# A change to a kernel

A Trainium2 kernel in raw Bass. Each change is traced through the code before it is run; then its result is given, and at the end why.

## The inputs

From the reference program:

~~~python
kernel_name = 'mk_adj_preln_d1_adj_r2_1bc152'
_drawn_inputs = setup_inputs
def setup_inputs(seed: int=0):
    np.random.seed(seed)
    _w = jnp.asarray
    def _rec_inputs():
        import jax
        import jax.numpy as jnp
        _gk = jax.random.key(seed)
        x = -0.0002928 + 1 * jax.random.normal(jax.random.fold_in(_gk, 1), (4096, 256), jnp.float32)
        _w = (1.0 + jnp.arange(4096, dtype=jnp.float32)) ** (-0.5)
        _w = _w / _w.mean()
        _pij = jnp.clip(0.00195312 * _w[:, None] * _w[None, :], 0.0, 1.0)
        _a = jax.random.uniform(jax.random.fold_in(_gk, 2), (4096, 4096)) < _pij
        _a = jnp.logical_or(_a, jnp.swapaxes(_a, -1, -2))
        _a = jnp.logical_or(_a, jnp.eye(4096, dtype=bool))
        _af = _a.astype(jnp.float32)
        _af = _af * jax.random.uniform(jax.random.fold_in(_gk, 3), (4096, 4096), jnp.float32, 0.05, 5.41998)
        adj = _af
        return (x, adj)
    x, adj = _rec_inputs()
    def _L0_gnn_setup():
        import jax, jax.numpy as jnp
        import numpy as np
        N = 4096
        D = 256
        key = jax.random.key(seed)
        ks = jax.random.split(key, 6)
        s = 1.0 / np.sqrt(D)
        return {'x': jax.random.normal(ks[0], (N, D), jnp.float32), 'spatial_encoding': jax.random.normal(ks[1], (N, N), jnp.float32), 'edge_encoding': jax.random.normal(ks[2], (N, N), jnp.float32), 'Wq': jax.random.normal(ks[3], (D, D), jnp.float32) * s, 'bq': jnp.zeros((D,), jnp.float32), 'Wk': jax.random.normal(ks[4], (D, D), jnp.float32) * s, 'bk': jnp.zeros((D,), jnp.float32), 'Wv': jax.random.normal(ks[5], (D, D), jnp.float32) * s, 'bv': jnp.zeros((D,), jnp.float32)}
    _L0_gnn_all = _L0_gnn_setup()
    _L0_gnn_in = {k: v for k, v in _L0_gnn_all.items() if k in ('Wq', 'bq', 'Wk', 'bk', 'Wv', 'bv')}
    del _L0_gnn_all
    return {'x': x, 'adj': adj, 'L0_gnn_Wq': _L0_gnn_in['Wq'], 'L0_gnn_bq': _L0_gnn_in['bq'], 'L0_gnn_Wk': _L0_gnn_in['Wk'], 'L0_gnn_bk': _L0_gnn_in['bk'], 'L0_gnn_Wv': _L0_gnn_in['Wv'], 'L0_gnn_bv': _L0_gnn_in['bv']}
def setup_inputs(seed=0):
    import zlib
    import numpy as np
    out = dict(_drawn_inputs(seed))
    spreads = {'L0_gnn_bq': (0.0, 0.71), 'L0_gnn_bk': (0.0, 0.8), 'L0_gnn_bv': (0.0, 0.1)}
    factors = {}
    for name, (base, spread) in spreads.items():
        noise = np.random.default_rng([zlib.crc32(name.encode()), seed]).standard_normal(out[name].shape)
        drawn = base * np.exp(spread * noise) if base else spread * noise
        out[name] = jnp.asarray(drawn.astype(out[name].dtype))
    for name, factor in factors.items():
        out[name] = (out[name] * factor).astype(out[name].dtype)
    return out
~~~

## The kernel

This version passes the check below. Parts that the changes do not touch are left out, as marked.

~~~python
import concourse.bass as bass
from concourse import mybir
from contextlib import ExitStack
def graph_attention_kernel(nc, x_groups, adj_units, w_pack, b_pack, bv, out):
    f32 = mybir.dt.float32
    f32r = mybir.dt.float32r
    ALU = mybir.AluOpType
    ACT = mybir.ActivationFunctionType
    AX = mybir.AxisListType
    P = 128
    D = 256
    DB = D // P
    GROUPS, _, GT, _ = x_groups.shape
    TILES = GROUPS * GT
    BLOCKS, UNITS = adj_units.shape[0], adj_units.shape[1]
    QB = adj_units.shape[4]
    QS = QB // P
    KT = adj_units.shape[3]
    BANK = KT * QB
    STEPS = BLOCKS * UNITS
    LAG = UNITS + 6
    HOLD = (STEPS - 5,)
    WARM = 16
    Q1_GROUP = 3
    SPLIT_PARTS = 4
    PARTS = GROUPS + 1
    XB = 3
    RING = 23
    PB = 3
    FIRST = UNITS
    EPS = 1e-5
    QSCALE = 0.5 * float(D) ** -0.5
    WB = 2 * DB * D + DB * D
    VW = D + 2
    ctx = ExitStack()
    with ctx:
        def sb(name, shape, dt=f32, within=ctx):
            return within.enter_context(nc.sbuf_tensor(name, shape, dt))
        def sem(name):
            return ctx.enter_context(nc.semaphore(name))
# ... lines 41 to 43 left out
        G = sb("G", [P, 2, DB, D], f32r)
# ... lines 45 to 51 left out
        row_terms = sb("row_terms", [P, TILES])
        query_bias = sb("query_bias", [P, DB])
        term_bias = sb("term_bias", [P, 1])
        inv_sum = sb("inv_sum", [P, QS])
        ring_a = sb("ring_a", [P, FIRST, BANK])
        with ExitStack() as early:
            wqk = sb("wqk", [P, 2, 2, DB, D], f32r, early)
            w_all = sb("w_all", [P, WB], f32, early)
        with ExitStack() as later:
            x_third = sb("x_third", [P, GT, D], f32, later)
            sb("between", [P, 3, BANK], f32, later)
            v_full = sb("v_full", [P, 2, 2, D], f32, later)
        ring_b = sb("ring_b", [P, RING - FIRST, BANK])
        with ExitStack() as prelude:
            x_pair = sb("x_pair", [P, 2, GT, D], f32, prelude)
            wv_T = sb("wv_T", [P, 2, DB, VW], f32r, prelude)
            stats = sb("stats", [P, GT, 6], f32, prelude)
            mean_var = sb("mean_var", [P, XB, GT, 2], f32, prelude)
            var_eps = sb("var_eps", [P, GT], f32, prelude)
            minus_mean = sb("minus_mean", [P, GT], f32, prelude)
# ... lines 72 to 74 left out
            bias_cols = sb("bias_cols", [P, 3 * DB], f32, prelude)
# ... lines 76 to 80 left out
        ps = ctx.enter_context(nc.psum_tensor("ps", [P, 8, BANK], f32))
        S_BANK, E_BANK, O_BANK, A_BANK, X_BANK = 0, 2, 4, 6, 7
        HT_BANK, V_BANKS = 2, (4, 6)
        wqk_nat = w_all[:, 0:2 * DB * D].rearrange("p (w o i) -> p w o i", w=2, o=DB)
        wv_nat = w_all[:, 2 * DB * D:WB].rearrange("p (i o) -> p i o", i=DB)
        bq_col = bias_cols[:, 0:DB]
        bk_pair = bias_cols[:, DB:3 * DB].rearrange("p (k n) -> p k n", k=DB)
        def slot(s):
            n = s % RING
            return ring_a[:, n, :] if n < FIRST else ring_b[:, n - FIRST, :]
        def slot_tiles(s):
            return slot(s).rearrange("p (k q) -> p k q", k=KT)
        def rows(g):
            return x_third[:, :, :] if g % XB == 2 else x_pair[:, g % XB]
        def part_of(p):
            if p < 2:
                return 0, range(p * GT // 2, (p + 1) * GT // 2)
            return p - 1, range(GT)
        def v_bank(g, pair):
            return V_BANKS[0 if g == GROUPS - 1 else pair]
        def o_bank(b):
            return S_BANK if b == BLOCKS - 1 else O_BANK
        def due(s):
            return None if s in HOLD else s - LAG - sum(h < s for h in HOLD)
        def bank_tiles(n):
            return ps[:, n, :].rearrange("p (k q) -> p k q", k=KT)
        s_w = [sem(f"w{c}_loaded") for c in "qk"]
        s_wv = sem("wv_biases_loaded")
        s_bv = sem("bv_loaded")
        s_bc = sem("bias_columns_loaded")
        s_x0 = [sem(f"x_half_loaded{i}") for i in range(2)]
        s_x = [sem(f"x_rows_loaded{b}") for b in range(XB)]
        s_adj = [sem(f"adj_loaded{n}") for n in range(RING)]
        s_xr = sem("x_res_loaded")
        s_out = sem("out_stored")
        s_zero = sem("ident_zeroed")
        s_ident = sem("ident_made")
        s_const = sem("constants_made")
        s_nhi = sem("wq_wk_hi_written")
        s_nlo = sem("wq_wk_lo_written")
        s_whi = sem("wv_hi_written")
        s_wlo = sem("wv_lo_written")
        s_bb = sem("bias_products_ready")
        s_g = sem("G_done")
        s_ghi = sem("G_hi_written")
        s_glo = sem("G_lo_written")
        s_bmm = sem("wk_bq_done")
        s_umm = sem("wq_bk_done")
        s_qb = sem("query_bias_written")
        s_bqk = sem("bq_bk_done")
        s_term = sem("term_bias_written")
        s_uhi = sem("wq_bk_hi_written")
        s_ulo = sem("wq_bk_lo_written")
        s_stat = sem("bn_stats_done")
# ... lines 135 to 140 left out
        s_norm2 = sem("two_x_tiles_normalized")
        s_vfull = sem("v_copied")
        s_ht = sem("h_transposed")
        s_hhi = sem("h_hi_written")
        s_hlo = sem("h_lo_written")
# ... lines 146 to 150 left out
        s_qlo = sem("q_lo_written")
# ... lines 152 to 173 left out
        def _(sp):
            def load_adj(s):
                if s >= RING:
                    sp.wait_ge(s_exp, s - RING + 1)
                sp.dma_start(slot(s), adj_units[s // UNITS, s % UNITS].rearrange("p k q -> p (k q)"))\
                    .then_inc(s_adj[s % RING], 16)
            def load_x(g):
                if g == 2:
                    sp.wait_ge(s_g, 1)
                if g >= XB:
                    sp.wait_ge(s_ht, DB * (g - XB + 2))
                sp.dma_start(rows(g), x_groups[g]).then_inc(s_x[g % XB], 16)
            def load_x_res(b):
                if b > 0:
                    sp.wait_ge(s_out, 16 * b)
                sp.dma_start(x_res[:, :, :], x_groups[b * QS // GT, :, b * QS % GT:b * QS % GT + QS])\
                    .then_inc(s_xr, 16)
            def store(b):
                sp.wait_ge(s_fin, b + 1)
                sp.dma_start(out[b], x_res[:, :, :]).then_inc(s_out, 16)
            for i in range(2):
                at = slice(i * GT // 2, (i + 1) * GT // 2)
                if i == 1:
                    sp.wait_ge(s_x0[0], 16)
                sp.dma_start(rows(0)[:, at], x_groups[0, :, at]).then_inc(s_x0[i], 16)
            sp.dma_start(w_all[:, 2 * DB * D:], w_pack[:, 2 * DB * D:WB]).then_inc(s_wv, 16)
            load_x(1)
            sp.dma_start(bv_rows[:, :], bass.AP(bv.tensor, 0, [[0, P], [1, D]])).then_inc(s_bv, 16)
            for s in range(2):
                load_adj(s)
            for g in range(2, GROUPS):
                load_x(g)
                load_adj(2 * g - 2)
                load_adj(2 * g - 1)
            for s in range(2 * GROUPS - 2, FIRST):
                load_adj(s)
            sp.wait_ge(s_glo, 1)
            sp.wait_ge(s_umm, 1)
            sp.wait_ge(s_ht, DB * (GROUPS - 1))
            for s in range(FIRST, RING - 2):
                load_adj(s)
            sp.wait_ge(s_vlo, 2 * GROUPS)
            for s in range(RING - 2, RING):
                load_adj(s)
            for s in range(RING, STEPS + UNITS):
                if s < STEPS:
                    load_adj(s)
                b, u = (s - RING) // UNITS, (s - RING) % UNITS
                if b >= 1 and u == 2:
                    store(b - 1)
                if u == 4:
                    if b == 0:
                        sp.wait_ge(s_vmm, TILES // 2)
                    load_x_res(b)
            for i in range(QS):
                sp.wait_ge((s_last, s_fin)[i], (1, BLOCKS)[i])
                sp.dma_start(out[BLOCKS - 1, :, i], x_res[:, i]).then_inc(s_out, 16)
            sp.wait_ge(s_out, 16 * (BLOCKS - 1 + QS))
        @block.gpsimd
        def _(pool):
            nc.gpsimd.memset(ident[:, :], 0.0).then_inc(s_zero, 1)
            pool.wait_ge(s_zero, 1)
            nc.gpsimd.affine_select(out=ident[:, :], in_=ident[:, :], compare_op=ALU.not_equal, fill=1.0,
                                    base=0, pattern=[[-1, P]], channel_multiplier=1).then_inc(s_ident, 1)
            nc.gpsimd.memset(minus_half[:, :], -0.5)
            nc.gpsimd.memset(ones[:, :], 1.0)
            nc.gpsimd.memset(v[:, :, D:VW].bitcast(f32), 1.0).then_inc(s_const, 1)
            pool.wait_ge(s_const, 1)
            def make_rstd(p):
                g, tiles = part_of(p)
                at = slice(tiles[0], tiles[-1] + 1)
                pool.wait_ge(s_ve, p + 1)
                nc.gpsimd.tensor_tensor(rstd[:, g % XB, at], var_eps[:, at], minus_half[:, at], ALU.pow)\
                    .then_inc(s_rstd, 1)
                if p > 0:
                    pool.wait_ge(s_off, p)
                nc.gpsimd.tensor_scalar(minus_mean[:, at], mean_var[:, g % XB, at, 0], -1.0, 0.0, ALU.mult, ALU.add)\
                    .then_inc(s_mm, 1)
                pool.wait_ge(s_mm, p + 1)
                pool.wait_ge(s_rstd, p + 1)
                nc.gpsimd.tensor_tensor(offset[:, g % XB, at], minus_mean[:, at], rstd[:, g % XB, at], ALU.mult)\
                    .then_inc(s_off, 1)
            def v_lo(g, pair):
                pool.wait_ge(s_vhi, 2 * g + pair + 1)
                t = GT * g + 2 * pair
                nc.gpsimd.tensor_tensor(v[:, t:t + 2, VW:VW + D], v_full[:, pair], v[:, t:t + 2, 0:D].bitcast(f32),
                                        ALU.subtract).then_inc(s_vlo, 1)
            for p in range(XB + 1):
                make_rstd(p)
            pool.wait_ge(s_norm2, 3)
            for g in range(GROUPS):
                v_lo(g, 0)
                v_lo(g, 1)
                if g + XB < GROUPS:
                    make_rstd(g + XB + 1)
            pool.wait_ge(s_bv, 16)
            for w in range(STEPS):
                b, u = w // UNITS, w % UNITS
                if u == 0:
                    pool.wait_ge(s_m, b + 1)
                m = m_row[:, b % 2].rearrange("p (one q) -> p one q", one=1).broadcast_to([P, KT, QB])
                nc.gpsimd.tensor_tensor(slot_tiles(w), slot_tiles(w), m, ALU.subtract).then_inc(s_sub, 1)
                if u == UNITS - 4:
                    pool.wait_ge(s_xr, 16 * (b + 1))
                    at = bv_rows[:, :].rearrange("p (one d) -> p one d", one=1).broadcast_to([P, QS, D])
                    nc.gpsimd.tensor_tensor(x_res[:, :, :], x_res[:, :, :], at, ALU.add).then_inc(s_xb, 1)
        @block.tensor
        def _(pe):
            pe.wait_ge(s_ident, 1)
            for _ in range(WARM):
                nc.tensor.transpose(ps[:, X_BANK, 0:P], ident[:, :], ident[:, :])
            def transpose_h(p):
                g, tiles = part_of(p)
                if p != 1 and p < SPLIT_PARTS:
                    pe.wait_ge(s_norm2, max(p, 1))
                if p > 0:
                    pe.wait_ge(s_norm, p)
                    pe.wait_ge(s_hlo, p)
                for ib in range(DB):
                    for j in tiles:
                        last = nc.tensor.transpose(ps[:, HT_BANK + ib, j * P:(j + 1) * P],
                                                   rows(g)[:, j, ib * P:(ib + 1) * P], ident[:, :])
                    last.then_inc(s_ht, 1)
            def split_product(dst, lhs, rhs):
                n = 0
                for ib in range(DB):
                    for a, c in ((0, 0), (0, 1), (1, 0)):
                        last = nc.tensor.matmul(dst, lhs(a, ib), rhs(c, ib), start=(n == 0), stop=(n == 3 * DB - 1))
                        n += 1
                return last
            def multiply_weights():
                pe.wait_ge(s_nhi, 2)
                for a, c in ((0, 0), (1, 0), (0, 1)):
                    if (a, c) != (0, 0):
                        pe.wait_ge(s_nlo, a + 2 * c)
                    for m in range(DB):
                        for ob in range(DB):
                            last = nc.tensor.matmul(ps[:, V_BANKS[1] + m, 0:D], wqk[:, 0, a, ob, m * P:(m + 1) * P],
                                                    wqk[:, 1, c, ob, :], start=(a + c + ob == 0),
                                                    stop=(c == 1 and ob == DB - 1))
                last.then_inc(s_g, 1)
            def multiply_biases():
                pe.wait_ge(s_bc, 16)
                for m in range(DB):
                    for ob in range(DB):
                        last = nc.tensor.matmul(ps[:, V_BANKS[0], 2 * DB + m:2 * DB + m + 1],
                                         wqk_nat[:, 1, ob, m * P:(m + 1) * P],
                                         bq_col[:, ob:ob + 1], start=(ob == 0), stop=(ob == DB - 1))
                last.then_inc(s_bmm, 1)
            def multiply_key_bias():
                for m in range(DB):
                    for ob in range(DB):
                        last = nc.tensor.matmul(ps[:, V_BANKS[0] + 1, 2 * m:2 * m + 2],
                                                wqk_nat[:, 0, ob, m * P:(m + 1) * P],
                                                bk_pair[:, ob, :], start=(ob == 0), stop=(ob == DB - 1))
                last.then_inc(s_umm, 1)
            def multiply_bias_pair():
                pe.wait_ge(s_bb, 1)
                pe.wait_ge(s_const, 1)
                for ob in range(DB):
                    last = nc.tensor.matmul(ps[:, V_BANKS[1], 0:1], ones[:, :],
                                            bias_products[:, ob:ob + 1], start=(ob == 0), stop=(ob == DB - 1))
                last.then_inc(s_bqk, 1)
            def project_q(b):
                if b >= 2:
                    pe.wait_ge(s_red, b - 1)
                for ob in range(DB):
                    for n, (a, c, ib) in enumerate((a, c, ib) for a, c in ((0, 0), (1, 0), (0, 1)) for ib in range(DB)):
                        if b == 0 and c == 1:
                            pe.wait_ge(s_hlo, 1)
                        last = nc.tensor.matmul(ps[:, X_BANK, ob * QB:(ob + 1) * QB],
                                                G[:, a, ib, ob * P:(ob + 1) * P], hT[:, c, ib, b * QB:(b + 1) * QB],
                                                start=(n == 0), stop=(n == 3 * DB - 1))
                last.then_inc(s_qmm, 1)
            def project_v(g, pair):
                if g > 0:
                    pe.wait_ge(s_vhi, 2 * g + pair if v_bank(g, pair) != V_BANKS[pair] else 2 * (g - 1) + pair + 1)
                for n in range(2):
                    t = GT * g + 2 * pair + n
                    last = split_product(ps[:, v_bank(g, pair) + n, 0:VW],
                                         lambda a, ib: hT[:, a, ib, t * P:(t + 1) * P],
                                         lambda c, ib: wv_T[:, c, ib, :])
                last.then_inc(s_vmm, 1)
            def scores(s):
                b, u = s // UNITS, s % UNITS
                if u == 0:
                    pe.wait_ge(s_qlo, b + 1)
                if s >= 2:
                    pe.wait_ge(s_add, s - 1)
                for k in range(KT):
                    at = (KT * u + k) * P
                    last = split_product(ps[:, S_BANK + s % 2, k * QB:(k + 1) * QB],
                                         lambda a, ib: hT[:, a, ib, at:at + P],
                                         lambda c, ib: qhl[:, b % 2, c, ib, :])
                last.then_inc(s_score, 1)
            def turn_max(b):
                pe.wait_ge(s_cols, b + 1)
                if b == 0:
                    pe.wait_ge(s_vhi, 2 * GROUPS - 2)
                if b + 1 < BLOCKS:
                    pe.wait_ge(s_qlo, b + 2)
                for i in range(QS):
                    last = nc.tensor.transpose(ps[:, X_BANK, i * P:(i + 1) * P], max_rows[:, i, :],
                                               ident[:, :])
                last.then_inc(s_turn, 1)
            def spread_max(b):
                pe.wait_ge(s_rows, b + 1)
                for i in range(QS):
                    last = nc.tensor.transpose(ps[:, X_BANK, i * P:(i + 1) * P], max_rows[:, i, :], ident[:, :])
                last.then_inc(s_bcast, 1)
            def weigh_values(w):
                b, u = w // UNITS, w % UNITS
                if w == 0:
                    pe.wait_ge(s_vlo, 2 * GROUPS)
                if u == 0 and b == BLOCKS - 1:
                    pe.wait_ge(s_add, STEPS)
                elif u == 0 and b > 0:
                    pe.wait_ge(s_fin, b)
                pe.wait_ge(s_plo, w + 1)
                for i in range(QS):
                    for k in range(KT):
                        n = KT * u + k
                        hi = p_hi[:, w % PB, k, i * P:(i + 1) * P]
                        lo = p_lo[:, w % PB, k, i * P:(i + 1) * P]
                        at = o_bank(b) + i
                        nc.tensor.matmul(ps[:, at, 0:VW], hi, v[:, n, 0:VW], start=(n == 0), stop=False)
                        nc.tensor.matmul(ps[:, at, 0:D], hi, v[:, n, VW:VW + D], start=False, stop=False)
                        last = nc.tensor.matmul(ps[:, at, 0:VW], lo, v[:, n, 0:VW], start=False,
                                                stop=(n == TILES - 1))
                    if w == STEPS - 1 and i == 0:
                        last.then_inc(s_half, 1)
                last.then_inc(s_pv, 1)
            multiply_weights()
            transpose_h(0)
            multiply_biases()
            pe.wait_ge(s_hhi, 1)
            pe.wait_ge(s_glo, 1)
            project_q(0)
            multiply_key_bias()
            multiply_bias_pair()
            transpose_h(1)
            pe.wait_ge(s_ulo, 1)
            project_v(0, 0)
            scores(0)
            transpose_h(2)
            pe.wait_ge(s_term, 1)
            project_v(0, 1)
            scores(1)
            for g in range(1, GROUPS):
                if 1 < g < GROUPS - 1:
                    transpose_h(g + 2)
                pe.wait_ge(s_hlo, g + 2)
                project_v(g, 0)
                if g == 1:
                    transpose_h(g + 2)
                scores(2 * g)
                if g == Q1_GROUP:
                    pe.wait_ge(s_vhi, 2 * g)
                    project_q(1)
                    scores(2 * g + 1)
                    pe.wait_ge(s_qlo, 2)
                    project_v(g, 1)
                elif g + 1 < GROUPS:
                    project_v(g, 1)
                    scores(2 * g + 1)
            scores(FIRST - 1)
            for s in range(FIRST, STEPS + LAG + len(HOLD)):
                b, u = s // UNITS, s % UNITS
                if s < STEPS:
                    scores(s)
                if s == FIRST:
                    project_v(GROUPS - 1, 1)
                if u == 0 and b <= BLOCKS:
                    turn_max(b - 1)
                if u == 1 and b <= BLOCKS:
                    spread_max(b - 1)
                if u == UNITS // 2 and b + 1 < BLOCKS:
                    project_q(b + 1)
                if s not in HOLD and due(s) >= 0:
                    weigh_values(due(s))
        @block.scalar
        def _(act):
            for w in range(2):
                nc.scalar.dma_start(w_all[:, w * DB * D:(w + 1) * DB * D], w_pack[:, w * DB * D:(w + 1) * DB * D])\
                    .then_inc(s_w[w], 16)
            nc.scalar.dma_start(bias_cols[:, :], b_pack).then_inc(s_bc, 16)
            for w in range(2):
                act.wait_ge(s_w[w], 16)
                nc.scalar.copy(wqk[:, w, 0], wqk_nat[:, w]).then_inc(s_nhi, 1)
            def h_hi(p):
                g, tiles = part_of(p)
                act.wait_ge(s_ht, DB * p + DB)
                nc.scalar.activation(hT[:, 0, :, (g * GT + tiles[0]) * P:(g * GT + tiles[-1] + 1) * P],
                                     ps[:, HT_BANK:HT_BANK + DB, tiles[0] * P:(tiles[-1] + 1) * P],
                                     ACT.Relu).then_inc(s_hhi, 1)
            def normalize(p):
                g, tiles = part_of(p)
                if 1 < p < SPLIT_PARTS:
                    tiles = tiles[GT // 2:]
                act.wait_ge(s_off, p + 1)
                for j in tiles:
                    last = nc.scalar.activation(rows(g)[:, j], rows(g)[:, j], ACT.Identity,
                                                bias=offset[:, g % XB, j:j + 1], scale=rstd[:, g % XB, j:j + 1])
                last.then_inc(s_norm, 1)
            def q_hi(b):
                act.wait_ge(s_qmm, b + 1)
                if b >= 2:
                    act.wait_ge(s_score, UNITS * (b - 1))
                for ob in range(DB):
                    nc.scalar.activation(qhl[:, b % 2, 0, ob, :], ps[:, X_BANK, ob * QB:(ob + 1) * QB], ACT.Identity,
                                         bias=query_bias[:, ob:ob + 1]).then_inc(s_qhi, 1)
            def v_hi(g, pair):
                act.wait_ge(s_vmm, 2 * g + pair + 1)
                if g > 0:
                    act.wait_ge(s_vlo, 2 * (g - 1) + pair + 1)
                t = GT * g + 2 * pair
                at = ps[:, v_bank(g, pair):v_bank(g, pair) + 2, :]
                nc.scalar.copy(v_full[:, pair], at[:, :, 0:D])
                nc.scalar.copy(v[:, t:t + 2, 0:D], at[:, :, 0:D])
                nc.scalar.activation(row_terms[:, t:t + 2], at[:, :, D], ACT.Identity, bias=term_bias[:, :],
                                     scale=QSCALE).then_inc(s_vhi, 1)
            act.wait_ge(s_wv, 16)
            nc.scalar.copy(wv_T[:, 0, :, 0:D], wv_nat).then_inc(s_whi, 1)
            act.wait_ge(s_g, 1)
            nc.scalar.mul(G[:, 0], ps[:, V_BANKS[1]:V_BANKS[1] + DB, 0:D], QSCALE).then_inc(s_ghi, 1)
            h_hi(0)
            act.wait_ge(s_bmm, 1)
            nc.scalar.mul(query_bias[:, :], ps[:, V_BANKS[0], 2 * DB:3 * DB], QSCALE).then_inc(s_qb, 1)
            normalize(1)
            act.wait_ge(s_qb, 1)
            q_hi(0)
            act.wait_ge(s_umm, 1)
            nc.scalar.copy(wv_T[:, 0, :, D:VW], ps[:, V_BANKS[0] + 1, 0:2 * DB].rearrange("p (i n) -> p i n", n=2))\
                .then_inc(s_uhi, 1)
            act.wait_ge(s_bqk, 1)
            nc.scalar.mul(term_bias[:, :], ps[:, V_BANKS[1], 0:1], QSCALE).then_inc(s_term, 1)
            h_hi(1)
            normalize(2)
            act.wait_ge(s_wlo, 1)
            act.wait_ge(s_term, 1)
            v_hi(0, 0)
            h_hi(2)
# ... lines 516 to 526 left out
            def exponential(w):
                act.wait_ge(s_sub, w + 1)
                if w >= 2:
                    act.wait_ge(s_plo, w - 1)
                nc.scalar.activation(ps[:, E_BANK + w % 2, :], slot(w), ACT.Exp, scale=2.0).then_inc(s_exp, 1)
            def write_p_hi(w):
                act.wait_ge(s_exp, w + 1)
                if w >= PB:
                    act.wait_ge(s_pv, w - PB + 1)
                nc.scalar.copy(p_hi[:, w % PB], bank_tiles(E_BANK + w % 2)).then_inc(s_phi, 1)
            def keep_max(b):
                act.wait_ge(s_bcast, b + 1)
                nc.scalar.copy(m_row[:, b % 2], ps[:, X_BANK, 0:QB]).then_inc(s_m, 1)
            for s in range(FIRST, STEPS + LAG + len(HOLD)):
                b, u = s // UNITS, s % UNITS
# ... lines 542 to 550 left out
        def _(dve):
            def tile_stats(g, j):
                if g == 0:
                    dve.wait_ge(s_x0[j * 2 // GT], 16)
                elif j == 0:
                    dve.wait_ge(s_mv, g + 1)
                    dve.wait_ge(s_x[g % XB], 16 * (g // XB + (1 if g % XB else 0)))
                nc.vector.bn_stats(stats[:, j], rows(g)[:, j]).then_inc(s_stat, 1)
            def part_stats(p):
                g, tiles = part_of(p)
                dve.wait_ge(s_stat, GT * g + tiles[-1] + 1)
                for j in tiles:
                    last = nc.vector.bn_aggr(mean_var[:, g % XB, j], stats[:, j])
                last.then_inc(s_mv, 1)
                dve.wait_ge(s_mv, p + 1)
                if p > 1:
                    dve.wait_ge(s_rstd, p)
                at = slice(tiles[0], tiles[-1] + 1)
                nc.vector.tensor_scalar(var_eps[:, at], mean_var[:, g % XB, at, 1], EPS, 1.0, ALU.add, ALU.mult)\
                    .then_inc(s_ve, 1)
            def normalize(p):
                g, tiles = part_of(p)
                dve.wait_ge(s_rstd, p + 1)
                for j in tiles[:GT // 2]:
                    last = nc.vector.tensor_scalar(rows(g)[:, j], rows(g)[:, j], mean_var[:, g % XB, j, 0:1],
                                                   rstd[:, g % XB, j:j + 1], ALU.subtract, ALU.mult)
                last.then_inc(s_norm2, 1)
            def h_lo(p):
                g, tiles = part_of(p)
                dve.wait_ge(s_hhi, p + 1)
                hi, lo = (hT[:, a, :, (g * GT + tiles[0]) * P:(g * GT + tiles[-1] + 1) * P] for a in range(2))
                nc.vector.scalar_tensor_tensor(lo, ps[:, HT_BANK:HT_BANK + DB, tiles[0] * P:(tiles[-1] + 1) * P], 0.0,
                                               hi.bitcast(f32), ALU.max, ALU.subtract).then_inc(s_hlo, 1)
            def q_lo(b):
                dve.wait_ge(s_qhi, DB * b + DB)
                for ob in range(DB):
                    last = nc.vector.scalar_tensor_tensor(qhl[:, b % 2, 1, ob, :],
                                                          ps[:, X_BANK, ob * QB:(ob + 1) * QB],
                                                          query_bias[:, ob:ob + 1], qhl[:, b % 2, 0, ob, :].bitcast(f32),
                                                          ALU.add, ALU.subtract)
                last.then_inc(s_qlo, 1)
            def add_adj(s):
                dve.wait_ge(s_score, s + 1)
                dve.wait_ge(s_adj[s % RING], 16 * (s // RING + 1))
                nc.vector.tensor_tensor(slot(s), ps[:, S_BANK + s % 2, :], slot(s), ALU.add).then_inc(s_add, 1)
            def running_max(s):
                b, u = s // UNITS, s % UNITS
                if u == 0:
                    return
                dve.wait_ge(s_add, s + 1)
                kept = acc[:, :] if b == 0 else ps[:, A_BANK, :]
                first = slot(s - 1) if u == 1 else kept
                to = acc[:, :] if u == UNITS - 1 else kept
                last = nc.vector.tensor_tensor(to, first, slot(s), ALU.max)
                if u == UNITS - 1:
                    last.then_inc(s_acc, 1)
                    dve.wait_ge(s_acc, b + 1)
                    if b > 0:
                        dve.wait_ge(s_bcast, b)
                    halves = acc[:, :].rearrange("p (k i n) -> p k i n", k=KT, i=QS)
                    nc.vector.tensor_tensor(max_rows[:, :, :], halves[:, 0], halves[:, 1], ALU.max)\
                        .then_inc(s_cols, 1)
            def reduce_max(b):
                dve.wait_ge(s_turn, b + 1)
                nc.vector.tensor_reduce(out=row_max[:, :], in_=ps[:, X_BANK, 0:QB].rearrange("p (i k) -> p i k", i=QS),
                                        axis=AX.X, op=ALU.max).then_inc(s_red, 1)
                term = row_terms[:, QS * b:QS * b + QS]
                dve.wait_ge(s_red, b + 1)
                nc.vector.tensor_tensor(row_shift[:, :], row_max[:, :], term, ALU.add).then_inc(s_shift, 1)
                dve.wait_ge(s_shift, b + 1)
                wide = [a.rearrange("p (i one) -> p i one", one=1).broadcast_to([P, QS, P])
                        for a in (row_shift[:, :], term)]
                nc.vector.tensor_tensor(max_rows[:, :, :], wide[0], wide[1], ALU.subtract).then_inc(s_rows, 1)
            def write_p_lo(w):
                dve.wait_ge(s_phi, w + 1)
                nc.vector.tensor_tensor(p_lo[:, w % PB], bank_tiles(E_BANK + w % 2), p_hi[:, w % PB].bitcast(f32),
                                        ALU.subtract).then_inc(s_plo, 1)
            def finish(b):
                dve.wait_ge(s_pv, UNITS * (b + 1))
                nc.vector.reciprocal(inv_sum[:, :], ps[:, O_BANK:O_BANK + QS, D]).then_inc(s_inv, 1)
                dve.wait_ge(s_inv, b + 1)
                dve.wait_ge(s_xb, b + 1)
                for i in range(QS):
                    last = nc.vector.scalar_tensor_tensor(x_res[:, i], ps[:, O_BANK + i, 0:D], inv_sum[:, i:i + 1],
                                                          x_res[:, i], ALU.mult, ALU.add)
                last.then_inc(s_fin, 1)
            def finish_last():
                dve.wait_ge(s_xb, BLOCKS)
                for i in range(QS):
                    dve.wait_ge((s_half, s_pv)[i], (1, STEPS)[i])
                    at = o_bank(BLOCKS - 1) + i
                    nc.vector.reciprocal(inv_sum[:, i:i + 1], ps[:, at, D:D + 1]).then_inc(s_inv, 1)
                    dve.wait_ge(s_inv, BLOCKS + i)
                    nc.vector.scalar_tensor_tensor(x_res[:, i], ps[:, at, 0:D], inv_sum[:, i:i + 1], x_res[:, i],
                                                   ALU.mult, ALU.add).then_inc((s_last, s_fin)[i], 1)
            for j in range(GT // 2):
                tile_stats(0, j)
            part_stats(0)
            for w in range(2):
                dve.wait_ge(s_nhi, w + 1)
                nc.vector.tensor_tensor(wqk[:, w, 1], wqk_nat[:, w], wqk[:, w, 0].bitcast(f32),
                                        ALU.subtract).then_inc(s_nlo, 1)
            dve.wait_ge(s_bc, 16)
            nc.vector.tensor_tensor(bias_products[:, :], bq_col, bk_pair[:, :, 0], ALU.mult).then_inc(s_bb, 1)
            normalize(0)
            for j in range(GT // 2, GT):
                tile_stats(0, j)
            part_stats(1)
            dve.wait_ge(s_ghi, 1)
            nc.vector.scalar_tensor_tensor(G[:, 1], ps[:, V_BANKS[1]:V_BANKS[1] + DB, 0:D], QSCALE,
                                           G[:, 0].bitcast(f32), ALU.mult, ALU.subtract).then_inc(s_glo, 1)
            h_lo(0)
            for j in range(GT):
                tile_stats(1, j)
            part_stats(2)
            dve.wait_ge(s_whi, 1)
            nc.vector.tensor_tensor(wv_T[:, 1, :, 0:D], wv_nat, wv_T[:, 0, :, 0:D].bitcast(f32),
                                    ALU.subtract).then_inc(s_wlo, 1)
            q_lo(0)
            dve.wait_ge(s_uhi, 1)
            nc.vector.tensor_tensor(wv_T[:, 1, :, D:VW], ps[:, V_BANKS[0] + 1, 0:2 * DB].rearrange("p (i n) -> p i n", n=2),
                                    wv_T[:, 0, :, D:VW].bitcast(f32), ALU.subtract).then_inc(s_ulo, 1)
            h_lo(1)
            normalize(2)
            for j in range(GT):
                tile_stats(2, j)
            part_stats(3)
            h_lo(2)
# ... lines 679 to 713 left out
def kernel(**inputs):
# ... lines 715 to 717 left out
    P, QB, KT, GT = 128, 256, 2, 4
# ... lines 719 to 721 left out
    wq, wk, wv = (np.asarray(inputs[f"L0_gnn_W{c}"]) for c in "qkv")
    bq, bk, bv = (np.asarray(inputs[f"L0_gnn_b{c}"]) for c in "qkv")
    def halves(a):
        return a.reshape(d // P, P, -1).transpose(1, 0, 2).reshape(P, -1)
# ... lines 726 to 737 left out
    args = [nc.dram_tensor(k, a.shape, mybir.dt.from_np(a.dtype), kind="ExternalInput").ap()
            for k, a in arrays.items()]
    out = nc.dram_tensor("out", [n // QB, P, QB // P, d], mybir.dt.float32, kind="ExternalOutput").ap()
# ... lines 741 to 744 left out
~~~

## The check

Each version is built for the chip and then run in the instruction-level simulator with its race detector on. The run must end, and the outputs must be finite and agree with the reference within bounds. A version can fail by a data race, a semaphore race, a deadlock, NaN or inf, wrong values, a read of memory that it has not written, or a refusal by the build. The simulator fills memory that was never written with NaN and refuses most reads of bytes that still belong to an earlier tile. The race detector takes semaphore waits and drains, with what follows from them, as order. Queue order serves between TensorE's matmuls and transposes, except in the row-tile case below; on another engine it does not order a compute instruction's write after an earlier compute instruction's read, whatever the distance. It also counts as data races, when nothing orders them, two engines on one PSUM bank and 32-partition quadrant, reads included; two matmuls from different row tiles of one tiling mode into one bank and quadrant; and two Pool instructions in which different Q7 cores both read or both write the same 16 partitions, the cores being counted from each operand's start partition. A wait on an engine's compute instruction covers its earlier compute instructions. Most reads of SBUF or PSUM bytes last written under another tensor's name are refused, padding included.

## Change 1, to the kernel above

~~~diff
--- before.py
+++ after.py
@@ -21,7 +21,7 @@
     LAG = UNITS + 6
     HOLD = (STEPS - 5,)
     WARM = 16
-    Q1_GROUP = 3
+    Q1_GROUP = GROUPS - 1
     SPLIT_PARTS = 4
     PARTS = GROUPS + 1
     XB = 3
@@ -55,13 +55,15 @@
         inv_sum = sb("inv_sum", [P, QS])
         ring_a = sb("ring_a", [P, FIRST, BANK])
         with ExitStack() as early:
-            wqk = sb("wqk", [P, 2, 2, DB, D], f32r, early)
+            wq = sb("wq", [P, 2, DB, D], f32r, early)
+            wk = sb("wk", [P, 2, DB, VW], f32r, early)
             w_all = sb("w_all", [P, WB], f32, early)
         with ExitStack() as later:
             x_third = sb("x_third", [P, GT, D], f32, later)
             sb("between", [P, 3, BANK], f32, later)
             v_full = sb("v_full", [P, 2, 2, D], f32, later)
         ring_b = sb("ring_b", [P, RING - FIRST, BANK])
+        sb("early_end", [P, 2 * 2 * DB])
         with ExitStack() as prelude:
             x_pair = sb("x_pair", [P, 2, GT, D], f32, prelude)
             wv_T = sb("wv_T", [P, 2, DB, VW], f32r, prelude)
@@ -116,8 +118,10 @@
         s_zero = sem("ident_zeroed")
         s_ident = sem("ident_made")
         s_const = sem("constants_made")
-        s_nhi = sem("wq_wk_hi_written")
-        s_nlo = sem("wq_wk_lo_written")
+        s_qwhi = sem("wq_hi_written")
+        s_kwhi = sem("wk_hi_written")
+        s_qwlo = sem("wq_lo_written")
+        s_kwlo = sem("wk_lo_written")
         s_whi = sem("wv_hi_written")
         s_wlo = sem("wv_lo_written")
         s_bb = sem("bias_products_ready")
@@ -125,7 +129,6 @@
         s_ghi = sem("G_hi_written")
         s_glo = sem("G_lo_written")
         s_bmm = sem("wk_bq_done")
-        s_umm = sem("wq_bk_done")
         s_qb = sem("query_bias_written")
         s_bqk = sem("bq_bk_done")
         s_term = sem("term_bias_written")
@@ -191,12 +194,12 @@
             def store(b):
                 sp.wait_ge(s_fin, b + 1)
                 sp.dma_start(out[b], x_res[:, :, :]).then_inc(s_out, 16)
-            for i in range(2):
-                at = slice(i * GT // 2, (i + 1) * GT // 2)
-                if i == 1:
-                    sp.wait_ge(s_x0[0], 16)
-                sp.dma_start(rows(0)[:, at], x_groups[0, :, at]).then_inc(s_x0[i], 16)
+            sp.dma_start(rows(0)[:, 0:GT // 2], x_groups[0, :, 0:GT // 2]).then_inc(s_x0[0], 16)
+            sp.dma_start(bias_cols[:, :], b_pack).then_inc(s_bc, 16)
+            sp.wait_ge(s_x0[0], 16)
+            sp.dma_start(rows(0)[:, GT // 2:GT], x_groups[0, :, GT // 2:GT]).then_inc(s_x0[1], 16)
             sp.dma_start(w_all[:, 2 * DB * D:], w_pack[:, 2 * DB * D:WB]).then_inc(s_wv, 16)
+            sp.wait_ge(s_x0[1], 16)
             load_x(1)
             sp.dma_start(bv_rows[:, :], bass.AP(bv.tensor, 0, [[0, P], [1, D]])).then_inc(s_bv, 16)
             for s in range(2):
@@ -208,7 +211,7 @@
             for s in range(2 * GROUPS - 2, FIRST):
                 load_adj(s)
             sp.wait_ge(s_glo, 1)
-            sp.wait_ge(s_umm, 1)
+            sp.wait_ge(s_bmm, 1)
             sp.wait_ge(s_ht, DB * (GROUPS - 1))
             for s in range(FIRST, RING - 2):
                 load_adj(s)
@@ -239,6 +242,10 @@
             nc.gpsimd.memset(ones[:, :], 1.0)
             nc.gpsimd.memset(v[:, :, D:VW].bitcast(f32), 1.0).then_inc(s_const, 1)
             pool.wait_ge(s_const, 1)
+            pool.wait_ge(s_w[1], 16)
+            nc.gpsimd.tensor_copy(wk[:, 0, :, 0:D], wqk_nat[:, 1]).then_inc(s_kwhi, 1)
+            pool.wait_ge(s_bc, 16)
+            nc.gpsimd.tensor_copy(wk[:, 0, :, D:VW], bk_pair).then_inc(s_kwhi, 1)
             def make_rstd(p):
                 g, tiles = part_of(p)
                 at = slice(tiles[0], tiles[-1] + 1)
@@ -260,7 +267,6 @@
                                         ALU.subtract).then_inc(s_vlo, 1)
             for p in range(XB + 1):
                 make_rstd(p)
-            pool.wait_ge(s_norm2, 3)
             for g in range(GROUPS):
                 v_lo(g, 0)
                 v_lo(g, 1)
@@ -302,33 +308,29 @@
                         n += 1
                 return last
             def multiply_weights():
-                pe.wait_ge(s_nhi, 2)
+                pe.wait_ge(s_qwhi, 1)
+                pe.wait_ge(s_kwhi, 2)
                 for a, c in ((0, 0), (1, 0), (0, 1)):
-                    if (a, c) != (0, 0):
-                        pe.wait_ge(s_nlo, a + 2 * c)
+                    if (a, c) == (1, 0):
+                        pe.wait_ge(s_qwlo, 1)
+                    if (a, c) == (0, 1):
+                        pe.wait_ge(s_kwlo, 2)
                     for m in range(DB):
                         for ob in range(DB):
-                            last = nc.tensor.matmul(ps[:, V_BANKS[1] + m, 0:D], wqk[:, 0, a, ob, m * P:(m + 1) * P],
-                                                    wqk[:, 1, c, ob, :], start=(a + c + ob == 0),
+                            last = nc.tensor.matmul(ps[:, V_BANKS[0] + m, 0:VW], wq[:, a, ob, m * P:(m + 1) * P],
+                                                    wk[:, c, ob, :], start=(a + c + ob == 0),
                                                     stop=(c == 1 and ob == DB - 1))
                 last.then_inc(s_g, 1)
-            def multiply_biases():
+            def multiply_query_bias():
                 pe.wait_ge(s_bc, 16)
                 for m in range(DB):
                     for ob in range(DB):
-                        last = nc.tensor.matmul(ps[:, V_BANKS[0], 2 * DB + m:2 * DB + m + 1],
-                                         wqk_nat[:, 1, ob, m * P:(m + 1) * P],
-                                         bq_col[:, ob:ob + 1], start=(ob == 0), stop=(ob == DB - 1))
+                        last = nc.tensor.matmul(ps[:, V_BANKS[1], m:m + 1], wqk_nat[:, 1, ob, m * P:(m + 1) * P],
+                                                bq_col[:, ob:ob + 1], start=(ob == 0), stop=(ob == DB - 1))
                 last.then_inc(s_bmm, 1)
-            def multiply_key_bias():
-                for m in range(DB):
-                    for ob in range(DB):
-                        last = nc.tensor.matmul(ps[:, V_BANKS[0] + 1, 2 * m:2 * m + 2],
-                                                wqk_nat[:, 0, ob, m * P:(m + 1) * P],
-                                                bk_pair[:, ob, :], start=(ob == 0), stop=(ob == DB - 1))
-                last.then_inc(s_umm, 1)
             def multiply_bias_pair():
                 pe.wait_ge(s_bb, 1)
+                pe.wait_ge(s_qb, 1)
                 pe.wait_ge(s_const, 1)
                 for ob in range(DB):
                     last = nc.tensor.matmul(ps[:, V_BANKS[1], 0:1], ones[:, :],
@@ -339,8 +341,8 @@
                     pe.wait_ge(s_red, b - 1)
                 for ob in range(DB):
                     for n, (a, c, ib) in enumerate((a, c, ib) for a, c in ((0, 0), (1, 0), (0, 1)) for ib in range(DB)):
-                        if b == 0 and c == 1:
-                            pe.wait_ge(s_hlo, 1)
+                        if b == 0 and ob == 0 and ib == 0:
+                            pe.wait_ge((s_hhi, s_glo, s_hlo)[a + 2 * c], 1)
                         last = nc.tensor.matmul(ps[:, X_BANK, ob * QB:(ob + 1) * QB],
                                                 G[:, a, ib, ob * P:(ob + 1) * P], hT[:, c, ib, b * QB:(b + 1) * QB],
                                                 start=(n == 0), stop=(n == 3 * DB - 1))
@@ -405,14 +407,12 @@
                 last.then_inc(s_pv, 1)
             multiply_weights()
             transpose_h(0)
-            multiply_biases()
-            pe.wait_ge(s_hhi, 1)
-            pe.wait_ge(s_glo, 1)
+            multiply_query_bias()
             project_q(0)
-            multiply_key_bias()
             multiply_bias_pair()
             transpose_h(1)
             pe.wait_ge(s_ulo, 1)
+            pe.wait_ge(s_wlo, 1)
             project_v(0, 0)
             scores(0)
             transpose_h(2)
@@ -426,14 +426,11 @@
                 project_v(g, 0)
                 if g == 1:
                     transpose_h(g + 2)
-                scores(2 * g)
                 if g == Q1_GROUP:
                     pe.wait_ge(s_vhi, 2 * g)
                     project_q(1)
-                    scores(2 * g + 1)
-                    pe.wait_ge(s_qlo, 2)
-                    project_v(g, 1)
-                elif g + 1 < GROUPS:
+                scores(2 * g)
+                if g + 1 < GROUPS:
                     project_v(g, 1)
                     scores(2 * g + 1)
             scores(FIRST - 1)
@@ -443,23 +440,21 @@
                     scores(s)
                 if s == FIRST:
                     project_v(GROUPS - 1, 1)
-                if u == 0 and b <= BLOCKS:
-                    turn_max(b - 1)
                 if u == 1 and b <= BLOCKS:
                     spread_max(b - 1)
                 if u == UNITS // 2 and b + 1 < BLOCKS:
                     project_q(b + 1)
                 if s not in HOLD and due(s) >= 0:
                     weigh_values(due(s))
+                if u == 0 and b <= BLOCKS:
+                    turn_max(b - 1)
         @block.scalar
         def _(act):
             for w in range(2):
                 nc.scalar.dma_start(w_all[:, w * DB * D:(w + 1) * DB * D], w_pack[:, w * DB * D:(w + 1) * DB * D])\
                     .then_inc(s_w[w], 16)
-            nc.scalar.dma_start(bias_cols[:, :], b_pack).then_inc(s_bc, 16)
-            for w in range(2):
-                act.wait_ge(s_w[w], 16)
-                nc.scalar.copy(wqk[:, w, 0], wqk_nat[:, w]).then_inc(s_nhi, 1)
+            act.wait_ge(s_w[0], 16)
+            nc.scalar.copy(wq[:, 0], wqk_nat[:, 0]).then_inc(s_qwhi, 1)
             def h_hi(p):
                 g, tiles = part_of(p)
                 act.wait_ge(s_ht, DB * p + DB)
@@ -492,19 +487,17 @@
                 nc.scalar.copy(v[:, t:t + 2, 0:D], at[:, :, 0:D])
                 nc.scalar.activation(row_terms[:, t:t + 2], at[:, :, D], ACT.Identity, bias=term_bias[:, :],
                                      scale=QSCALE).then_inc(s_vhi, 1)
+            act.wait_ge(s_g, 1)
+            nc.scalar.mul(G[:, 0], ps[:, V_BANKS[0]:V_BANKS[0] + DB, 0:D], QSCALE).then_inc(s_ghi, 1)
+            nc.scalar.copy(wv_T[:, 0, :, D:VW], ps[:, V_BANKS[0]:V_BANKS[0] + DB, D:VW]).then_inc(s_uhi, 1)
+            h_hi(0)
             act.wait_ge(s_wv, 16)
             nc.scalar.copy(wv_T[:, 0, :, 0:D], wv_nat).then_inc(s_whi, 1)
-            act.wait_ge(s_g, 1)
-            nc.scalar.mul(G[:, 0], ps[:, V_BANKS[1]:V_BANKS[1] + DB, 0:D], QSCALE).then_inc(s_ghi, 1)
-            h_hi(0)
             act.wait_ge(s_bmm, 1)
-            nc.scalar.mul(query_bias[:, :], ps[:, V_BANKS[0], 2 * DB:3 * DB], QSCALE).then_inc(s_qb, 1)
+            nc.scalar.mul(query_bias[:, :], ps[:, V_BANKS[1], 0:DB], QSCALE).then_inc(s_qb, 1)
             normalize(1)
             act.wait_ge(s_qb, 1)
             q_hi(0)
-            act.wait_ge(s_umm, 1)
-            nc.scalar.copy(wv_T[:, 0, :, D:VW], ps[:, V_BANKS[0] + 1, 0:2 * DB].rearrange("p (i n) -> p i n", n=2))\
-                .then_inc(s_uhi, 1)
             act.wait_ge(s_bqk, 1)
             nc.scalar.mul(term_bias[:, :], ps[:, V_BANKS[1], 0:1], QSCALE).then_inc(s_term, 1)
             h_hi(1)
@@ -646,10 +639,13 @@
             for j in range(GT // 2):
                 tile_stats(0, j)
             part_stats(0)
-            for w in range(2):
-                dve.wait_ge(s_nhi, w + 1)
-                nc.vector.tensor_tensor(wqk[:, w, 1], wqk_nat[:, w], wqk[:, w, 0].bitcast(f32),
-                                        ALU.subtract).then_inc(s_nlo, 1)
+            dve.wait_ge(s_qwhi, 1)
+            nc.vector.tensor_tensor(wq[:, 1], wqk_nat[:, 0], wq[:, 0].bitcast(f32), ALU.subtract).then_inc(s_qwlo, 1)
+            dve.wait_ge(s_kwhi, 2)
+            nc.vector.tensor_tensor(wk[:, 1, :, 0:D], wqk_nat[:, 1], wk[:, 0, :, 0:D].bitcast(f32),
+                                    ALU.subtract).then_inc(s_kwlo, 1)
+            nc.vector.tensor_tensor(wk[:, 1, :, D:VW], bk_pair, wk[:, 0, :, D:VW].bitcast(f32),
+                                    ALU.subtract).then_inc(s_kwlo, 1)
             dve.wait_ge(s_bc, 16)
             nc.vector.tensor_tensor(bias_products[:, :], bq_col, bk_pair[:, :, 0], ALU.mult).then_inc(s_bb, 1)
             normalize(0)
@@ -657,19 +653,19 @@
                 tile_stats(0, j)
             part_stats(1)
             dve.wait_ge(s_ghi, 1)
-            nc.vector.scalar_tensor_tensor(G[:, 1], ps[:, V_BANKS[1]:V_BANKS[1] + DB, 0:D], QSCALE,
+            dve.wait_ge(s_uhi, 1)
+            nc.vector.scalar_tensor_tensor(G[:, 1], ps[:, V_BANKS[0]:V_BANKS[0] + DB, 0:D], QSCALE,
                                            G[:, 0].bitcast(f32), ALU.mult, ALU.subtract).then_inc(s_glo, 1)
+            nc.vector.tensor_tensor(wv_T[:, 1, :, D:VW], ps[:, V_BANKS[0]:V_BANKS[0] + DB, D:VW],
+                                    wv_T[:, 0, :, D:VW].bitcast(f32), ALU.subtract).then_inc(s_ulo, 1)
             h_lo(0)
+            dve.wait_ge(s_whi, 1)
+            nc.vector.tensor_tensor(wv_T[:, 1, :, 0:D], wv_nat, wv_T[:, 0, :, 0:D].bitcast(f32),
+                                    ALU.subtract).then_inc(s_wlo, 1)
             for j in range(GT):
                 tile_stats(1, j)
             part_stats(2)
-            dve.wait_ge(s_whi, 1)
-            nc.vector.tensor_tensor(wv_T[:, 1, :, 0:D], wv_nat, wv_T[:, 0, :, 0:D].bitcast(f32),
-                                    ALU.subtract).then_inc(s_wlo, 1)
             q_lo(0)
-            dve.wait_ge(s_uhi, 1)
-            nc.vector.tensor_tensor(wv_T[:, 1, :, D:VW], ps[:, V_BANKS[0] + 1, 0:2 * DB].rearrange("p (i n) -> p i n", n=2),
-                                    wv_T[:, 0, :, D:VW].bitcast(f32), ALU.subtract).then_inc(s_ulo, 1)
             h_lo(1)
             normalize(2)
             for j in range(GT):
~~~

### Trace

1. The hunks, in order.
   - `Q1_GROUP` goes from 3 to 7 (GROUPS = 8, given 32 tiles of 128 rows and GT = 4).
   - `wqk` splits into `wq` and a wider `wk` (258 columns), and `early_end` is added.
   - `s_nhi`/`s_nlo` split in four, and `s_umm` goes.
   - SP takes over the `bias_cols` load and waits for `s_x0[1]` before `load_x(1)`; the ring wait becomes `s_bmm`.
   - Pool writes wk hi and drops its `s_norm2` wait.
   - PE folds the key-bias product into the G product (banks 4, 5), puts the query bias in bank 6, and moves waits in `project_q(0)`.
   - PE moves `project_q(1)`, and `turn_max` goes after `weigh_values`.
   - ACT and DVE reorder the G, wv and bias writes.

2. Layout. Offsets are in bytes from the end of `ring_a`, with UNITS = 16.
   - `wq` is 2·2·256·4 = 4096, `wk` 2·2·258·4 = 4128 and `w_all` 1536·4 = 6144, so `early` is 14368.
   - `later` is 4096 + 6144 + 4096 = 14336, and `ring_b` is 7·2048 = 14336.
   - Does the tail of `w_all` fall on `x_pair`? `early_end` is 8·4 = 32 bytes at 14336..14368, exactly the excess.

   Growth is 32 bytes. Several large tensors are in lines left out, so the total cannot be formed.

3. Aliases. `wq` is 0..4096, `wk` 4096..8224, wq_nat 8224..10272, wk_nat 10272..12320, wv_nat 12320..14368. `x_third` is 0..4096, and the `v_full` pairs are 10240..12288 and 12288..14336.
   - `x_third` is loaded after `s_g`; PE has then read wq, having waited for the hi and lo writes.
   - `v_hi(0, 0)` writes over wq_nat's last 32 bytes and wk_nat. ACT first waits `s_wlo`, which covers DVE's earlier kwlo and qwlo reads; DVE's wait `s_kwhi` 2 covers Pool's read.
   - PE's wk_nat read in `multiply_query_bias` precedes `project_v(0, 0)`, whose `s_vmm` ACT waits for.
   - `v_full[:, 1]` reaches wv_nat; its readers are ACT itself and the `s_wlo` instruction.

   These alias orders hold.

4. Ring loads. Slots 16..20 cover 0..10240, including wk and part of wq_nat. SP waits `s_glo`, which covers DVE's readers and, through `s_kwhi` and `s_qwhi`, the Pool and ACT ones. It waits `s_bmm`, which is behind the G product on PE, and `s_ht` 14, which covers part 6 (group 5, the last in `x_third`). Slots 21 and 22 wait `s_vlo` 16. The lost `s_umm` guarded a product that no longer exists.

5. New Pool copies. `wk[:, 0, :, 0:D]` and `wqk_nat[:, 1]` are both [128, 2, 256]; `bk_pair` is [128, 2, 2], matching D:VW. All are SBUF operands, legal for Pool, and start at partition 0, so Q7 cores do not cross. The waits are `s_w[1]` 16 (the wk half) and `s_bc` 16. Two increments make `s_kwhi` 2, and both consumers wait for 2. `s_kwlo` 2 likewise needs both DVE writes.

6. G product. For m = 0 and 1, banks 4 and 5 each hold one group: start only at a = c = ob = 0, stop at c = 1, ob = 1. The width is 258 fp32, inside a 2 KiB bank. Columns D:VW give wq^T·bk_pair, the value of the removed product. ACT reads both banks (`s_ghi`, `s_uhi`); DVE waits for both before reading. Do ACT and DVE meet there? No: ACT's next PSUM read is banks 2 and 3. `project_v(0, 0)` rewrites 4 and 5 only after `s_ulo`, which is behind the `s_glo` read.

7. Bank 6. The query bias goes to columns 0 and 1. The m = 1 start clears bits, but the m = 0 data stays and its group is closed, as the Trainium skill's PSUM page states (bits are cleared, not data). ACT reads after `s_bmm`; `multiply_bias_pair` overwrites column 0 only after `s_qb`; `project_v(0, 1)` waits `s_term`. Bank 7 then needs `q_lo(0)` finished, and `scores(0)` has waited `s_qlo` 1.

8. `project_q(0)`: at ob = 0, ib = 0 the indices 0, 1, 2 choose `s_hhi`, `s_glo`, `s_hlo`. G hi precedes `h_hi(0)` on ACT, so `s_hhi` covers it. The next ob follows on the same queue.

9. Opening deadlock hunt.
   - DVE's `s_kwhi` needs Pool, which needs only loads.
   - DVE's `s_ghi`/`s_uhi` need `s_g`, whose weights are earlier on DVE.
   - `h_hi(0)` needs `s_ht` 2, and `transpose_h(0)` needs `s_norm2` 1, set before DVE's G wait.
   - `s_whi` follows `h_hi(0)` and needs one load.
   - `q_hi(0)` needs `s_off` 2, through `normalize(1)` ahead of it, then `s_qmm`, both fed by earlier instructions.

   There is no cycle.

10. Dropped `s_norm2` 3. What relied on it? `make_rstd(4)` rewrites `rstd[:, 0]` and `offset[:, 0]`. Its ACT readers are in `normalize(1)`, before `v_hi(0, 0)`, whose `s_vhi` Pool waited for; the DVE readers precede the `s_ve` 5 instruction. For p = 6 (slot 2), `s_ve` 7 follows the reload of x group 5, which waits `s_ht` 8, set after `transpose_h(3)` saw `s_norm2` 3 and `s_norm` 3. `v_lo` needs only `s_vhi`. The wait carried no data order.

11. `project_q(1)` at g = 7. PE waits `s_vhi` 14, i.e. `v_hi(6, 1)`, the last reader of bank 7 as a v bank; `v_bank(7, *)` is 4. At g = 3, `project_v(3, 1)` is now ordinary. `scores(14)` and `scores(15)` need only adds up to 13; `scores(16)` needs `s_qlo` 2. The ACT and DVE calls of `q_hi(1)` and `q_lo(1)` are in lines left out. The earlier PE order forced `q_hi(1)` before `v_hi(Q1_GROUP, 1)`; the same order at 7 serves, as `project_v(7, 1)` now follows `scores(16)`.

12. `turn_max` after `weigh_values`. At s = 16 due is -6, so nothing intervenes but `project_v(7, 1)`, which already preceded it. At s = 32, w = 10 is block 0, whose maximum was turned at s = 16. At s = STEPS the hold makes w = STEPS - 23, also an older block. `weigh_values` waits `s_plo` w+1; there would be a cycle if DVE placed `reduce_max(b - 1)` before that `write_p_lo(w)`. DVE's main loop is left out, so this stays an unseen condition. Bank 7's sequence (turn, spread at u = 1, project at u = 8) keeps its order.

13. SP: `s_bc` has one incrementer, and the `s_x0` waits depend on loads alone.

14. Weighing. No printed line gives a race, wrong value or cycle. The riskiest new access is `v_hi(0, 0)` over the shifted `w_all`, closed by `act.wait_ge(s_wlo, 1)` and the `s_vmm` wait. The residual risk is the unseen DVE and ACT order around `turn_max` and `project_q(1)`, plus 32 bytes of space. The forecast is a pass.

Verdict before the run: it passes the check (chance of passing: 82 in 100).

### Result

The version passed the check. It also gave the right result on a Trainium2 chip.

## Why change 1 passed

A near version failed with a data race:

~~~text
RaceCondition: Single-core race (core 0)
READ(wv_T) without proper synchronization with prior op WRITE(wv_T) which is DVE instruction #20, but this READ is only synchronized with DVE instructions through #19.
Prior Instruction I-10207 : DVE TensorTensor wait:S[wv_hi_written]>=1 out=[dt.float32r@wv_T_set+516:[[1032, 128], [258, 2], [1, 256]]] in=[dt.float32@w_all_set+1024:[[1536, 128], [1, 512]], dt.float32@wv_T_set:[[1032, 128], [258, 2], [1, 256]]] op=AluOpType.subtract  update:S[wv_lo_written]++1
[cut]
~~~

From that version to this one:

~~~diff
--- before.py
+++ after.py
@@ -413,4 +413,5 @@
             transpose_h(1)
             pe.wait_ge(s_ulo, 1)
+            pe.wait_ge(s_wlo, 1)
             project_v(0, 0)
             scores(0)
~~~

It holds because PE waits for both low-half writes of `wv_T` before `project_v(0, 0)`. In the kernel before the change, DVE issued the `s_wlo` subtraction before the `s_ulo` one. PE's single `pe.wait_ge(s_ulo, 1)` therefore covered both, since a wait on an engine's compute instruction covers its earlier compute instructions (a rule of the check as stated).

The change swaps them. DVE now runs `G[:, 1]`, the `s_ulo` write, `h_lo(0)`, and only then the `s_wlo` write. `s_ulo` no longer covers columns 0:D, and `transpose_h(1)`'s `pe.wait_ge(s_hlo, 1)` reaches only `h_lo(0)`. The first `s_qlo` wait, in `scores(0)`, comes after the read.

The near version lacks only `pe.wait_ge(s_wlo, 1)`. Its message names the pair: a read of `wv_T` ordered through DVE #19, while DVE #20 writes `wv_T` at 516 = 2·258 and updates `wv_lo_written`. Counting DVE instructions in the printed order makes `h_lo(0)` the 19th and that subtraction the 20th. The high half was not exposed: PE's `s_qb` wait in `multiply_bias_pair` covers ACT's earlier `s_whi` copy.

The passing version also gave the right result on a Trainium2 chip.

The trace in hindsight. The deciding place was not traced, however: step 3 uses `s_wlo` only as ACT's wait for overwriting `w_all`, and step 9 treats the reordering only as a deadlock question. No step asks who orders DVE's `wv_T[:, 1, :, 0:D]` write before PE's reads, and step 14 names `v_hi(0, 0)` as the riskiest access instead.

Steps 11 and 12 rest partly on left-out ACT and DVE lines, and step 2 leaves the space total open. The pass settles all three for the simulator and the build: the 32 bytes fit, and the later positions of `project_q(1)` and `turn_max` neither hang nor race.

To carry over. When a change swaps two writes on one engine, find each consumer that waited only for the later one's semaphore, and check that it now waits for whichever write comes last, as PE does here with `s_wlo`.
